# A change to a kernel

A Trainium2 kernel in raw Bass. Each change is traced through the code before it is run; then its result is given, and at the end why.

## The kernel

This version passes the check below. Parts that the changes do not touch are left out, as marked.

~~~python
from contextlib import ExitStack
import numpy as np
import concourse.bass as bass
from concourse import mybir
F32 = mybir.dt.float32
F16 = mybir.dt.float16
I32 = mybir.dt.int32
ALU = mybir.AluOpType
ACT = mybir.ActivationFunctionType
AX = mybir.AxisListType
P = 128
BATCH, SEQ, HID = 4, 512, 1024
TOK = BATCH * SEQ
HEADS, KV_HEADS = 32, 8
HD = HID // HEADS
PER_KV = HEADS // KV_HEADS
KV = KV_HEADS * HD
QKV = HID + 2 * KV
KT = HID // P
SEQ_TILES = SEQ // P
CHUNK = 16
BLOCK_CHUNKS = P // CHUNK
N_CHUNKS = SEQ // CHUNK
TOP = 8
INNER = 3584
IC = 256
MLP_CHUNKS = INNER // IC
UNITS = 12
UW = 512
EPS = 1e-5
W_SCALE = 256.0
X1_SCALE = 16.0
MASKED = -30000.0
TAKEN = 3.0e38
TAKEN_OVER = 1.0e38
PARTS = ((0, 0), (0, 1), (1, 0))
X_CREDIT = 8
PROJ_READ_CREDIT = 2
S_CREDIT = 3
ST_CREDIT = 37
EXP_CREDIT = 2
ONE = 1
EDGE_CREDIT = 2
W_SLOTS = 3
STAGE_DMAS = 12
STAGE_COUNT = 16 * STAGE_DMAS
def hold(eng, passed):
    eng.sem_inc(passed, 1)
def host_constants():
    inv = (np.float32(1.0) / np.float32(10000.0) ** (np.arange(0, HD, 2, dtype=np.float32) / np.float32(HD))).astype(np.float32)
    freq = np.arange(SEQ, dtype=np.float32)[:, None] * inv[None, :]
    both = np.concatenate([freq, freq], axis=1).T
    sign = np.where(np.arange(HD) < HD // 2, -1.0, 1.0)[:, None].astype(np.float32)
    unscale = np.float32(1.0 / W_SCALE)
    cos = np.tile(np.cos(both) * unscale, (PER_KV, 1))
    sin = np.tile(np.sin(both) * sign * unscale, (PER_KV, 1))
# ... lines 57 to 74 left out
def attention(nc, xT, x, wqkvT, woT, rotary, const16, const32, x1):
    with ExitStack() as ctx:
        sb = lambda name, shape, dt: ctx.enter_context(nc.sbuf_tensor(name, shape, dt))
        sem = lambda name: ctx.enter_context(nc.semaphore(name))
        wqkv = [sb(f"wqkv{p}", [P, KT, QKV], F16) for p in range(2)]
        wo = [sb(f"wo{p}", [P, KT, HID], F16) for p in range(2)]
# ... lines 81 to 87 left out
        ot = [sb(f"ot{p}", [P, KV_HEADS, SEQ], F16) for p in range(2)]
# ... lines 89 to 115 left out
        bank = [ctx.enter_context(nc.psum_tensor(f"bank{i}", [P, 512], F32)) for i in range(8)]
# ... lines 117 to 119 left out
        ident = c16[:, 0:P]
# ... lines 121 to 127 left out
        w_lo = sem("w_lo")
# ... lines 129 to 131 left out
        proj_done = sem("proj_done")
# ... lines 133 to 151 left out
        ot_done = sem("ot_done")
# ... lines 153 to 160 left out
        def batches(eng, body):
            with eng.Fori(0, BATCH - 1) as b:
                body(b, True)
            body(BATCH - 1, False)
        K0, Q0, Q1, K1, V0, Q2, HEAD = 0, 1, 2, 3, 4, 8, 9
        BODY_QUERIES = KV_HEADS - 3
        PROJ = HEAD + BODY_QUERIES + 2 * SEQ_TILES
        ROPES = 10
        QUERY_ROPE = (1, 2, 4, 5, 6, 7, 8, 9)
        HEAD_ROPE = {K0: 0, Q0: 1, Q1: 2, K1: 3, Q2: 4}
        def body_tiles(b):
            return b * PROJ + HEAD
        def next_head(b):
            return body_tiles(b) + BODY_QUERIES
        def head_bank(i, first):
            return bank[5] if (i % 2 == 0 if first else i < V0 or i % 2 == 1) else bank[3]
        def output_bank(n):
            return bank[5] if n % 2 == 0 else bank[3]
        BESIDE_OUTPUT = {0: (0, 1, 2), 2: (3, 4, 5), 3: (6, 7, 8), 5: (9, 10)}
        S_UNITS = [(0, range(4)), (1, range(2)), (1, range(2, 4))] + [(i, range(j, j + 1)) for i in (2, 3) for j in range(4)]
        GROUP_S = len(S_UNITS)
        PIECES = (((0, 0),), ((0, 1), (384, 3)), ((0, 2),))
        PIECE_AT, PIECE_N = (0, 512, 1024), (512, 512, 256)
        KEY_AT = (0, 512, 1024, 512 + 384)
        GROUP_ST = PER_KV * len(PIECES)
        def x_tile(kt):
            return xin[:, kt, :] if kt < 4 else y[:, (kt - 4) // 2, (kt % 2) * SEQ:(kt % 2 + 1) * SEQ]
        block = ctx.enter_context(nc.Block())
        @block.sync
        def _(sp):
# ... lines 191 to 195 left out
            def load_x(b):
                sp.wait_ge(x_lo, b * KT + KT)
                hold(sp, passed)
                for kt in range(KT):
                    sp.dma_start(x_tile(kt), xT[b, kt * P:(kt + 1) * P, :]).then_inc(x_loaded[kt], 16)
# ... lines 201 to 220 left out
            def send_first(b, first):
                send(b, 0, None, 0, first)
                send(b, 1, 0, None)
                send(b, 2, 1, None)
            def send_second(b, first):
                send(b, 3, None, 1, first)
                send(b, 4, 2, None)
            send_first(0, True)
            send_second(0, True)
            def batch(b, more):
# ... lines 231 to 247 left out
                for t in range(SEQ_TILES):
                    s = t % 2
                    sp.wait_ge(y_done, b * SEQ_TILES + t + 1)
                    hold(sp, passed)
                    sp.dma_start(x1[b, t * P:(t + 1) * P, :], y[:, s, :]).then_inc(y_stored[s], 16)
# ... lines 253 to 260 left out
        def _(pool):
            pool.sem_inc(st_done, ST_CREDIT)
            pool.sem_inc(bias_turned, ONE)
            pool.sem_inc(pv_done, ONE)
            pool.sem_inc(ot_done, ONE)
            pool.sem_inc(edge_done, EDGE_CREDIT)
            for s in range(2):
                pool.sem_inc(stage_sent[s], STAGE_COUNT)
                pool.sem_inc(y_stored[s], 16)
            nc.gpsimd.memset(power[:, :], -0.5).then_inc(pool_set, 1)
            nc.gpsimd.memset(ones[:, :], 1.0).then_inc(pool_set, 1)
            nc.gpsimd.memset(zero[:, :], 0.0).then_inc(pool_set, 1)
            nc.gpsimd.memset(bias[:, :, :, :], 0.0).then_inc(pool_set, 1)
            pool.wait_ge(pool_set, 4)
            def rotate(b, n, tile):
                pool.wait_ge(proj_read, tile + 1 + PROJ_READ_CREDIT)
                nc.gpsimd.tensor_tensor(r_sin[:, :], r_sin[:, :], rot[:, 1, :], ALU.mult).then_inc(sin_done, 1)
                pool.wait_ge(sin_done, b * ROPES + n + 1)
                nc.gpsimd.tensor_tensor(r_out[:, :], r_cos[:, :], r_sin[:, :], ALU.add).then_inc(rotated, 1)
                pool.wait_ge(rot_hi, b * ROPES + n + 1)
                nc.gpsimd.tensor_tensor(stage[:, n % 2, 1, :], r_out[:, :], stage[:, n % 2, 0, :], ALU.subtract).then_inc(stage_full, 1)
            def edges(b, g, i):
                pool.wait_ge(edge_ready, b * (2 * KV_HEADS) + 2 * g + i - 1)
                pool.wait_ge(st_done, b * (KV_HEADS * GROUP_ST) + (g - 1) * GROUP_ST + ST_CREDIT)
                nc.gpsimd.tensor_tensor(edge_diag[:, g % 2, i - 2, :, :], ident.unsqueeze(1).broadcast_to([P, PER_KV, P]),
                                        edge[:, i % 2, :].unsqueeze(2).broadcast_to([P, PER_KV, P]), ALU.mult).then_inc(edge_done, 1)
            for i in (K0, Q0, Q1, K1, Q2):
                rotate(0, HEAD_ROPE[i], i)
            for i in (2, 3):
                edges(0, 0, i)
            def batch(b, more):
                def low(g):
                    pool.wait_ge(o_done, b * KV_HEADS + g + 1)
                    nc.gpsimd.tensor_tensor(ot[1][:, g, :], o_norm[:, :], ot[0][:, g, :], ALU.subtract).then_inc(ot_done, 1)
                def norm_power(t):
                    s = t % 2
                    pool.wait_ge(var_done, b * SEQ_TILES + t + 1)
                    nc.gpsimd.tensor_tensor(rstd[:, s:s + 1], var_eps[:, s:s + 1], power[:, :], ALU.pow).then_inc(rstd_done, 1)
                for g in range(KV_HEADS):
                    if g:
                        low(g - 1)
                    if g + 1 < KV_HEADS:
                        for i in (2, 3):
                            edges(b, g + 1, i)
                    if g < BODY_QUERIES:
                        rotate(b, QUERY_ROPE[g + 3], body_tiles(b) + g)
                    elif more:
                        i = (K0, Q0, Q1)[g - BODY_QUERIES]
                        rotate(b + 1, HEAD_ROPE[i], next_head(b) + i)
                if more:
                    rotate(b + 1, HEAD_ROPE[K1], next_head(b) + K1)
                low(KV_HEADS - 1)
                if more:
                    rotate(b + 1, HEAD_ROPE[Q2], next_head(b) + Q2)
                for t in range(SEQ_TILES):
                    norm_power(t)
                    if more and t < 2:
                        edges(b + 1, 0, t + 2)
            batches(pool, batch)
        @block.scalar
        def _(act):
            def split_x(b):
                for kt in range(KT):
                    act.wait_ge(x_loaded[kt], b * 16 + 16)
                    nc.scalar.activation(xs[0][:, kt, :], x_tile(kt), ACT.Copy).then_inc(x_hi, 1)
            act.sem_inc(exp_done, EXP_CREDIT)
            split_x(0)
            for u in range(2 * KT):
                kt, s = u % KT, u % W_SLOTS
                w16 = wqkv[0] if u < KT else wo[0]
                act.wait_ge(w_loaded[s], 16 * (u // W_SLOTS + 1))
                nc.scalar.activation(w16[:, kt, :], w_in[:, s * QKV:s * QKV + w16.shape[2]], ACT.Copy, scale=W_SCALE).then_inc(w_hi, 1)
            def rotated_hi(b, n):
                act.wait_ge(rotated, b * ROPES + n + 1)
                act.wait_ge(stage_sent[n % 2], b * (ROPES // 2 * STAGE_COUNT) + (n // 2 + 1) * STAGE_COUNT)
                nc.scalar.activation(stage[:, n % 2, 0, :], r_out[:, :], ACT.Copy).then_inc(rot_hi, 1)
            for n in range(5):
                rotated_hi(0, n)
            def batch(b, more):
                for g in range(KV_HEADS):
                    slot = g % 4
                    act.wait_ge(bias_turned, b * (2 * KV_HEADS) + 2 * g + 1 + ONE)
                    nc.scalar.activation(q_stack[96:128, slot, 0:2, :], bias_t[0][96:128, :].rearrange("p (j n) -> p j n", j=2),
                                         ACT.Copy).then_inc(bias_in_a, 1)
                    act.wait_ge(pv_done, b * KV_HEADS + g + ONE)
                    for j in range(PER_KV):
                        for k in range(len(PIECES)):
                            u = j * len(PIECES) + k
                            act.wait_ge(st_done, b * (KV_HEADS * GROUP_ST) + g * GROUP_ST + u + 1 + ST_CREDIT)
                            nc.scalar.activation(probs[:, j, PIECE_AT[k]:PIECE_AT[k] + PIECE_N[k]], st_bank[u % 2][:, 0:PIECE_N[k]],
                                                 ACT.Exp, scale=float(HD) ** -0.5).then_inc(exp_done, 1)
                    if g < BODY_QUERIES:
                        rotated_hi(b, QUERY_ROPE[g + 3])
                    elif more:
                        rotated_hi(b + 1, g - BODY_QUERIES)
                    if more and g == BODY_QUERIES - 1:
                        act.wait_ge(proj_done, next_head(b))
                        split_x(b + 1)
                if more:
                    rotated_hi(b + 1, HEAD_ROPE[K1])
                    rotated_hi(b + 1, HEAD_ROPE[Q2])
            batches(act, batch)
        @block.tensor
        def _(pe):
            def product(out, lhs, rhs, n):
                def one(i):
                    kt, (a, c) = i // 3, PARTS[i % 3]
                    return nc.tensor.matmul(out, lhs(a, kt), rhs(c, kt), start=(i == 0), stop=(i == 3 * KT - 1))
                return [lambda i=i: one(i) for i in range(n)]
            pe.wait_ge(const_in, 48)
            pe.wait_ge(indicator_in, 16 * KV_HEADS)
            pe.wait_ge(pool_set, 4)
            pe.wait_ge(w_lo, KT)
            def proj_room(tile, back):
                pe.wait_ge(proj_read, tile - back + 1 + PROJ_READ_CREDIT)
            def column_tile(to, c):
                return product(to[:, :], lambda a, kt: wqkv[a][:, kt, c * P:(c + 1) * P], lambda a, kt: xs[a][:, kt, :], 3 * KT)
            def head_tile(i, first):
                to = head_bank(i, first)
                if V0 <= i < V0 + SEQ_TILES:
                    t = i - V0
                    return product(to[:, 0:KV], lambda a, kt: xs[a][:, kt, t * P:(t + 1) * P],
                                   lambda a, kt: wqkv[a][:, kt, HID + KV:QKV], 3 * KT)
                return column_tile(to, {K0: KT, K1: KT + 1, Q0: 0, Q1: 1, Q2: 2}[i])
            def scores(b, g, u):
                i, heads = S_UNITS[u]
                pe.wait_ge(s_read, b * (KV_HEADS * GROUP_S) + g * GROUP_S + u + (S_CREDIT if g == 0 and u == 0 else 1))
                n, out = P * (i + 1), s_bank[(g * GROUP_S + u) % 3]
                for k, j in enumerate(heads):
                    nc.tensor.matmul(out[:, k * n:(k + 1) * n], q_stack[0:96, g % 4, j, P * i:n], k_stack[0:96, g, 0:n],
                                     start=(k == 0), stop=True, skip_group_check=True)
                    last = nc.tensor.matmul(out[:, (k + 1) * n - P:(k + 1) * n], ident, causal_qk, start=False, stop=True,
                                            skip_group_check=True)
                last.then_inc(s_done, 1)
            def begin_scores(b, g):
                for n in ((0, 1) if g == 0 else (QUERY_ROPE[g],)):
                    pe.wait_ge(stage_sent[n % 2], b * (ROPES // 2 * STAGE_COUNT) + (n // 2 + 2) * STAGE_COUNT)
            def run(passes, tile, back, beside=(), every=4, b=None):
                beside = list(beside)
                proj_room(tile, back)
                for k, f in enumerate(passes):
                    last = f()
                    if k == len(passes) - 1:
                        last.then_inc(proj_done, 1)
                    if k % every == every - 1 and beside:
                        scores(b, 0, beside.pop(0))
# ... lines 407 to 413 left out
            def batch(b, more):
                def values(g):
                    calls = []
                    for kb in range(SEQ_TILES):
                        for bank_, lhs in ((o_bank, v[:, kb, HD * g:HD * (g + 1)]), (sum_bank, ones[:, :])):
                            def one(kb=kb, bank_=bank_, lhs=lhs):
                                for j in range(PER_KV):
                                    last = nc.tensor.matmul(bank_[32 * j:32 * j + 32, P * kb:SEQ], lhs,
                                                            probs[:, j, KEY_AT[kb]:KEY_AT[kb] + SEQ - P * kb],
                                                            start=(kb == 0), stop=True, skip_group_check=True)
                                return last
                            calls.append(one)
                    return calls
                def scores_by_key(g, j, k):
                    u = j * len(PIECES) + k
                    pe.wait_ge(exp_done, b * (KV_HEADS * GROUP_ST) + g * GROUP_ST + u - 1 + EXP_CREDIT)
                    out = st_bank[u % 2]
                    for at, kb in PIECES[k]:
                        nc.tensor.matmul(out[:, at:at + SEQ - P * kb], k_stack[:, g, P * kb:P * (kb + 1)],
                                         q_stack[:, g % 4, j, P * kb:SEQ], start=(at == 0), stop=True, skip_group_check=True)
                        last = nc.tensor.matmul(out[:, at:at + P], ident, causal_kq, start=False, stop=True, skip_group_check=True)
                        if kb in (1, 2):
                            last = nc.tensor.matmul(out[:, at + P:at + 2 * P], same_chunk, edge_diag[:, g % 2, kb - 1, j, :],
                                                    start=False, stop=True, skip_group_check=True)
                    last.then_inc(st_done, 1)
                def begin_values(g):
                    pe.wait_ge(exp_done, b * (KV_HEADS * GROUP_ST) + (g + 1) * GROUP_ST + EXP_CREDIT)
                    pe.wait_ge(o_read, b * KV_HEADS + g + ONE)
                for g in range(KV_HEADS):
                    if g < BODY_QUERIES:
# ... lines 444 to 451 left out
                    def scores_ahead(n):
                        for _ in range(n):
                            if ahead:
                                u = ahead.pop(0)
                                if u == 0:
                                    begin_scores(b, g + 1)
                                scores(b, g + 1, u)
                    scores_ahead(2)
                    pe.wait_ge(bias_done, b * (KV_HEADS * SEQ_TILES) + SEQ_TILES * (g + 1))
                    pe.wait_ge(exp_done, b * (KV_HEADS * GROUP_ST) + g * GROUP_ST + EXP_CREDIT)
                    if g == 0:
                        pe.wait_ge(proj_read, body_tiles(b) + PROJ_READ_CREDIT)
                    for k in range(2):
                        for jj in range(2):
                            for i in range(SEQ_TILES):
                                at = jj * SEQ + i * P
                                last = nc.tensor.transpose(bias_t[k][96:128, at:at + P], bias[:, i, 2 * k + jj, :], ident)
                        last.then_inc(bias_turned, 1)
                    if value:
                        begin_values(g - 1)
                        for n, f in enumerate(value):
                            last = f()
                            if n == len(value) - 1:
                                last.then_inc(pv_done, 1)
                            if n in (3, 7):
                                scores_ahead(1)
# ... lines 478 to 483 left out
                        proj_room(tile, 1)
                    for u in range(GROUP_ST):
                        scores_by_key(g, *divmod(u, len(PIECES)))
                        for f in project[2 * u:2 * u + 2]:
                            last = f()
                        if project and u == GROUP_ST - 1:
                            last.then_inc(proj_done, 1)
                        if u % 3 != 2:
                            scores_ahead(1)
                    scores_ahead(GROUP_S)
                if more:
                    run(head_tile(K1, False), next_head(b) + K1, 1)
                begin_values(KV_HEADS - 1)
                for f in values(KV_HEADS - 1):
                    last = f()
                last.then_inc(pv_done, 1)
                if more:
                    for i in range(V0, HEAD):
                        run(head_tile(i, False), next_head(b) + i, 2)
                    begin_scores(b + 1, 0)
                pe.wait_ge(w_lo, 2 * KT)
                pe.wait_ge(ot_done, b * KV_HEADS + KV_HEADS + ONE)
                outputs = next_head(b) + (HEAD if more else 0)
                for n in range(2 * SEQ_TILES):
                    t, h = divmod(n, 2)
                    run(product(output_bank(n)[:, :], lambda a, kt: ot[a][:, kt, t * P:(t + 1) * P],
                                lambda a, kt: wo[a][:, kt, h * 512:(h + 1) * 512], 3 * KT),
                        outputs + n, 1 if n == 0 else 2, BESIDE_OUTPUT.get(n, ()) if more else (), 6, b + 1)
            batches(pe, batch)
        @block.vector
        def _(dve):
            def split_x(b):
                for kt in range(KT):
                    dve.wait_ge(x_hi, b * KT + kt + 1)
                    nc.vector.tensor_tensor(xs[1][:, kt, :], x_tile(kt), xs[0][:, kt, :], ALU.subtract).then_inc(x_lo, 1)
            dve.sem_inc(x_lo, X_CREDIT)
            split_x(0)
            for u in range(2 * KT):
                kt, s = u % KT, u % W_SLOTS
                w16 = wqkv if u < KT else wo
                w32 = w_in[:, s * QKV:s * QKV + w16[0].shape[2]]
                dve.wait_ge(w_hi, u + 1)
                nc.vector.scalar_tensor_tensor(out=w16[1][:, kt, :], in0=w32, scalar=W_SCALE, in1=w16[0][:, kt, :],
                                               op0=ALU.mult, op1=ALU.subtract).then_inc(w_lo, 1)
            dve.sem_inc(proj_read, PROJ_READ_CREDIT)
            dve.sem_inc(s_read, S_CREDIT)
# ... lines 530 to 533 left out
            def step(ins):
                steps[0] += 1
                ins.then_inc(dve_step, 1)
            def stepped():
                dve.wait_ge(dve_step, steps[1] + steps[0])
            def rotate(b, n, number, from_bank):
                tile = from_bank[:, :]
                dve.wait_ge(proj_done, number + 1)
                if not (isinstance(b, int) and b * ROPES + n == 0):
                    dve.wait_ge(rotated, b * ROPES + n)
                nc.vector.tensor_tensor(r_cos[:, :], tile, rot[:, 0, :], ALU.mult)
                nc.vector.stream_shuffle(out=r_sin[:, :], in_=tile, mask=[(i + HD // 2) % HD for i in range(HD)]).then_inc(proj_read, 1)
            def row_tile(b, g, i):
# ... lines 547 to 581 left out
                if i == 0:
                    dve.wait_ge(bias_turned, b * (2 * KV_HEADS) + 2 * g + ONE)
                nc.vector.tensor_tensor(bias[:, i, :, 0:n], source, row_max, ALU.subtract).then_inc(bias_done, 1)
            def normalise(b, g):
                dve.wait_ge(pv_done, b * KV_HEADS + g + 1 + ONE)
                step(nc.vector.transpose(sum_turned[:, :], sum_bank[:, :]))
                stepped()
# ... lines 589 to 591 left out
                stepped()
                dve.wait_ge(ot_done, b * KV_HEADS + g + ONE)
                nc.vector.tensor_tensor(o_norm[:, :], o_bank[:, :], row_inv[:, :], ALU.mult).then_inc(o_read, 1)
                dve.wait_ge(o_read, b * KV_HEADS + g + 1 + ONE)
                if g == 0:
                    dve.wait_ge(proj_done, body_tiles(b))
                nc.vector.tensor_copy(ot[0][:, g, :], o_norm[:, :]).then_inc(o_done, 1)
            def take_values(b, t, number, from_bank):
                dve.wait_ge(proj_done, number + 1)
                if t == 0:
                    dve.wait_ge(pv_done, b * KV_HEADS + ONE)
                nc.vector.tensor_copy(v[:, t, :], from_bank[:, 0:KV]).then_inc(proj_read, 1)
            for i in (K0, Q0, Q1, K1):
# ... lines 605 to 613 left out
            def batch(b, more):
                steps[0], steps[1] = 0, b * DVE_STEPS + DVE_GROUP_STEPS
                for g in range(KV_HEADS):
                    ahead = g + 1 < KV_HEADS
                    if ahead:
                        row_tile(b, g + 1, 0)
                    dve.wait_ge(bias_turned, b * (2 * KV_HEADS) + 2 * g + 2 + ONE)
                    nc.vector.tensor_copy(q_stack[96:128, g % 4, 2:4, :], bias_t[1][96:128, :].rearrange("p (j n) -> p j n", j=2)).then_inc(bias_in_d, 1)
                    if more and g == BODY_QUERIES:
# ... lines 623 to 643 left out
                def add_residual(t):
                    s = t % 2
                    dve.wait_ge(y_loaded[s], b * 32 + 16 * (t // 2 + 1))
                    for h in range(2):
                        n = 2 * t + h
                        half = y[:, s, h * 512:(h + 1) * 512]
                        dve.wait_ge(proj_done, outputs + n + 1)
                        nc.vector.scalar_tensor_tensor(out=half, in0=output_bank(n)[:, :], scalar=1.0 / (W_SCALE * W_SCALE), in1=half,
                                                       op0=ALU.mult, op1=ALU.add).then_inc(proj_read, 1)
                        dve.wait_ge(proj_read, outputs + n + 1 + PROJ_READ_CREDIT)
                        step(nc.vector.bn_stats(stats[:, s, h, :], half))
                    stepped()
# ... lines 656 to 659 left out
                def norm(t):
                    s = t % 2
                    dve.wait_ge(rstd_done, b * SEQ_TILES + t + 1)
                    nc.vector.tensor_scalar(y[:, s, :], y[:, s, :], mean_var[:, s, 0:1], rstd[:, s:s + 1], ALU.subtract,
                                            ALU.mult).then_inc(y_done, 1)
                if more:
                    row_tile(b + 1, 0, 0)
# ... lines 667 to 681 left out
DVE_GROUP_STEPS = 4 * 1 + 2 * 2
DVE_STEPS = KV_HEADS * DVE_GROUP_STEPS + KV_HEADS * 3 + SEQ_TILES * 3
def mlp(nc, x1, w_units, z_units, s_units, ident32, out):
    with ExitStack() as ctx:
        sb = lambda name, shape, dt: ctx.enter_context(nc.sbuf_tensor(name, shape, dt))
        sem = lambda name: ctx.enter_context(nc.semaphore(name))
        TILES = TOK // P
        TT = TOK // 512
        x1s = [sb(f"x1s{p}", [P, KT, TOK], F16) for p in range(2)]
        acc = sb("acc", [P, TILES, HID], F32)
        wset = [[sb(f"wset{s}{p}", [P, UNITS, UW], F16) for p in range(2)] for s in range(2)]
        w_raw = sb("w_raw", [P, 2, UW], I32)
        rows = sb("rows", [P, UW], F32)
        z_all = sb("z_all", [P, 2, UW], I32)
        s_all = sb("s_all", [P, 2, UW], F32)
        silu = sb("silu", [P, 2, 512], F32)
        hidden = sb("hidden", [P, 2, 512], F32)
        hs = [sb(f"hs{p}", [P, 2, 2, 512], F16) for p in range(2)]
        ident = hidden[:, 0, 0:P]
        stats = sb("stats2", [P, 4, 2, 6], F32)
        mean_var = sb("mean_var2", [P, 4, 2], F32)
        var_eps = sb("var_eps2", [P, 4], F32)
        rstd = sb("rstd2", [P, 4], F32)
        power = sb("power2", [P, 4], F32)
        bank = [ctx.enter_context(nc.psum_tensor(f"mbank{i}", [P, 512], F32)) for i in range(8)]
        gate_bank, up_bank, down_bank = bank[0:4:2], bank[1:4:2], bank[4:8]
        ident_in = sem("ident_in")
        acc_in = [sem(f"acc_in{k}") for k in range(TT)]
        turned = sem("turned")
        turned_hi = sem("turned_hi")
        turned_read = sem("turned_read")
# ... lines 713 to 723 left out
        down_done = sem("down_done")
        acc_done = sem("acc_done")
# ... lines 726 to 728 left out
        out_done = sem("out_done")
        stored = sem("stored")
        power_set = sem("power_set")
        passed = sem("passed2")
        DOWN_CREDIT = 33
        TILE_DOWNS = 8
        CHUNK_DOWNS = TT * TILE_DOWNS
        GLUS = 2 * TT
        PAIRS = MLP_CHUNKS // 2
        x1_rows = x1.rearrange("b (t p) h -> p (b t) h", p=P)
        out_rows = out.rearrange("b (t p) h -> p (b t) h", p=P)
        def pairs(eng, body):
            with eng.Fori(0, PAIRS - 1) as i:
                body(i * 2, 0, True)
                body(i * 2 + 1, 1, True)
            body(MLP_CHUNKS - 2, 0, True)
            body(MLP_CHUNKS - 1, 1, False)
        ORDER = (("glu", 0), ("glu", 1), ("down", 0), ("glu", 2), ("down", 1), ("glu", 3), ("down", 2), ("down", 3))
        BEHIND = {("glu", 0): (0, 1), ("glu", 1): (2, 3), ("down", 0): (4,), ("glu", 2): (5, 6), ("down", 1): (7,),
                  ("glu", 3): (8, 9), ("down", 2): (10,), ("down", 3): (11,)}
        block = ctx.enter_context(nc.Block())
        @block.sync
        def _(sp):
            def load_unit(c, k):
                s = k % 2
                sp.wait_ge(unit_lo, c * UNITS + k + 1)
                hold(sp, passed)
                sp.dma_start(w_raw[:, s, :], w_units[c, k]).then_inc(unit_in[s], 16)
                sp.dma_start(rows[64 * s:64 * s + 1, :], z_units[c, k:k + 1, :].bitcast(F32)).then_inc(unit_in[s], 16)
                sp.dma_start(rows[64 * s + 32:64 * s + 33, :], s_units[c, k:k + 1, :]).then_inc(unit_in[s], 16)
            sp.dma_start(ident, ident32).then_inc(ident_in, 16)
            for k in range(TT):
                sp.dma_start(acc[:, 4 * k:4 * k + 4, :], x1_rows[:, 4 * k:4 * k + 4, :]).then_inc(acc_in[k], 16)
            with sp.Fori(0, MLP_CHUNKS) as c:
                for k in range(UNITS):
                    load_unit(c, k)
            for t in range(TILES):
                sp.wait_ge(out_done, t + 1)
                sp.dma_start(out_rows[:, t, :], acc[:, t, :]).then_inc(stored, 16)
            sp.wait_ge(stored, 16 * TILES)
        @block.gpsimd
        def _(pool):
            pool.sem_inc(down_done, DOWN_CREDIT)
            nc.gpsimd.memset(power[:, :], -0.5).then_inc(power_set, 1)
            with pool.Fori(0, MLP_CHUNKS) as c:
                for k in range(UNITS):
                    s = k % 2
                    pool.wait_ge(unit_in[s], c * (48 * UNITS // 2) + 48 * (k // 2 + 1))
                    pool.wait_ge(scaled, c * UNITS + k + 1)
                    hold(pool, passed)
                    nc.gpsimd.partition_broadcast(z_all[:, s, :], rows[64 * s:64 * s + 1, :].bitcast(I32), channels=P).then_inc(spread, 1)
                    nc.gpsimd.partition_broadcast(s_all[:, s, :], rows[64 * s + 32:64 * s + 33, :], channels=P).then_inc(spread, 1)
            pool.wait_ge(power_set, 1)
            for k in range(TT):
                pool.wait_ge(var_done, k + 1)
                nc.gpsimd.tensor_tensor(rstd[:, :], var_eps[:, :], power[:, :], ALU.pow).then_inc(rstd_done, 1)
        @block.scalar
        def _(act):
            act.sem_inc(glu_done, 2)
            def unit_high(c, s, k):
                if k == 0:
                    act.wait_ge(down_done, c * CHUNK_DOWNS + 1)
                act.wait_ge(scaled, c * UNITS + k + 1 + 2)
                nc.scalar.activation(wset[s][0][:, k, :], w_raw[:, k % 2, :].bitcast(F32), ACT.Copy).then_inc(unit_hi, 1)
            for k in range(UNITS):
                unit_high(0, 0, k)
            for r in range(2 * TILES):
                t, h = divmod(r, 2)
                act.wait_ge(turned, r + 1)
                nc.scalar.activation(x1s[0][:, 4 * h:4 * h + 4, t * P:(t + 1) * P], down_bank[r % 4][:, :].rearrange("p (k t) -> p k t", k=4),
                                     ACT.Copy, scale=X1_SCALE).then_inc(turned_hi, 1)
            def chunk(c, s, more):
                for kind, tt in ORDER:
                    behind = BEHIND[kind, tt] if more else ()
                    if kind == "glu":
                        for j in range(2):
                            n = 2 * tt + j
                            act.wait_ge(gu_done, c * GLUS + n + 1)
                            act.wait_ge(glu_done, c * GLUS + n + 1)
                            nc.scalar.activation(silu[:, j, :], gate_bank[j][:, :], ACT.Silu, scale=1.0 / (W_SCALE * X1_SCALE)).then_inc(silu_done, 1)
                            act.wait_ge(glu_done, c * GLUS + n + 1 + 2)
                            act.wait_ge(down_done, c * CHUNK_DOWNS + TILE_DOWNS * (tt - 1) + DOWN_CREDIT)
                            nc.scalar.activation(hs[0][:, tt % 2, j, :], hidden[:, j, :], ACT.Copy).then_inc(h_hi, 1)
                            if behind:
                                unit_high(c + 1, 1 - s, behind[j])
                    elif behind:
                        unit_high(c + 1, 1 - s, behind[0])
            pairs(act, chunk)
        @block.tensor
        def _(pe):
            pe.wait_ge(ident_in, 16)
            for r in range(2 * TILES):
                t, h = divmod(r, 2)
                if r % 8 == 0:
                    pe.wait_ge(acc_in[r // 8], 16)
                if r >= 4:
                    pe.wait_ge(turned_read, r - 3)
                for k in range(4):
                    last = nc.tensor.transpose(down_bank[r % 4][:, k * P:(k + 1) * P], acc[:, t, (4 * h + k) * P:(4 * h + k + 1) * P], ident)
                last.then_inc(turned, 1)
            pe.wait_ge(turned_read, 2 * TILES)
            def chunk(c, s, more):
                for kind, tt in ORDER:
                    if kind == "glu":
                        for j in range(2):
                            n = 2 * tt + j
                            if n == 0:
                                pe.wait_ge(unit_lo, c * UNITS + 8 + 2)
                            pe.wait_ge(glu_done, c * GLUS + n + 1)
                            for first, to in ((0, gate_bank), (4, up_bank)):
                                for i in range(3 * KT):
                                    kt, (a, x) = i // 3, PARTS[i % 3]
                                    last = nc.tensor.matmul(to[j][:, :], wset[s][a][:, first + kt // 2, (kt % 2) * IC + j * P:(kt % 2) * IC + (j + 1) * P],
                                                            x1s[x][:, kt, 512 * tt:512 * (tt + 1)], start=(i == 0), stop=(i == 3 * KT - 1))
                            last.then_inc(gu_done, 1)
                    else:
                        if tt == 0:
                            pe.wait_ge(unit_lo, c * UNITS + UNITS + 2)
                        pe.wait_ge(h_lo, c * GLUS + 2 * tt + 2)
                        for m in range(TILE_DOWNS):
                            tl, h = divmod(m, 2)
                            pe.wait_ge(acc_done, c * CHUNK_DOWNS + TILE_DOWNS * tt + m + 1)
                            for i in range(6):
                                j, (a, w) = i // 3, PARTS[i % 3]
                                last = nc.tensor.matmul(down_bank[m % 4][:, :], hs[a][:, tt % 2, j, tl * P:(tl + 1) * P],
                                                        wset[s][w][:, 8 + 2 * j + h, :], start=(i == 0), stop=(i == 5))
                            last.then_inc(down_done, 1)
            pairs(pe, chunk)
        @block.vector
        def _(dve):
            dve.sem_inc(unit_lo, 2)
            dve.sem_inc(scaled, 2)
            dve.sem_inc(acc_done, 4)
            def unit_scale(c, k):
                s = k % 2
                raw, w = w_raw[:, s, :], w_raw[:, s, :].bitcast(F32)
                dve.wait_ge(spread, c * (2 * UNITS) + 2 * k + 2)
                dve.wait_ge(unit_in[s], c * (48 * UNITS // 2) + 48 * (k // 2 + 1))
                nc.vector.tensor_tensor(w, raw, z_all[:, s, :], ALU.subtract).then_inc(centred, 1)
                dve.wait_ge(centred, c * UNITS + k + 1)
                nc.vector.scalar_tensor_tensor(out=w, in0=w, scalar=W_SCALE, in1=s_all[:, s, :], op0=ALU.mult, op1=ALU.mult).then_inc(scaled, 1)
            def unit_low(c, s, k):
                dve.wait_ge(unit_hi, c * UNITS + k + 1)
                nc.vector.tensor_tensor(wset[s][1][:, k, :], w_raw[:, k % 2, :].bitcast(F32), wset[s][0][:, k, :], ALU.subtract).then_inc(unit_lo, 1)
            for k in range(UNITS):
                unit_scale(0, k)
                if k:
                    unit_low(0, 0, k - 1)
            unit_low(0, 0, UNITS - 1)
            for r in range(2 * TILES):
                t, h = divmod(r, 2)
                dve.wait_ge(turned_hi, r + 1)
                nc.vector.scalar_tensor_tensor(out=x1s[1][:, 4 * h:4 * h + 4, t * P:(t + 1) * P],
                                               in0=down_bank[r % 4][:, :].rearrange("p (k t) -> p k t", k=4), scalar=X1_SCALE,
                                               in1=x1s[0][:, 4 * h:4 * h + 4, t * P:(t + 1) * P], op0=ALU.mult,
                                               op1=ALU.subtract).then_inc(turned_read, 1)
            def chunk(c, s, more):
                for kind, tt in ORDER:
                    behind = BEHIND[kind, tt] if more else ()
                    if kind == "glu":
                        for j in range(2):
                            n = 2 * tt + j
                            dve.wait_ge(silu_done, c * GLUS + n + 1)
                            nc.vector.scalar_tensor_tensor(out=hidden[:, j, :], in0=up_bank[j][:, :], scalar=1.0 / (W_SCALE * X1_SCALE),
                                                           in1=silu[:, j, :], op0=ALU.mult, op1=ALU.mult).then_inc(glu_done, 1)
                            if behind:
                                unit_scale(c + 1, behind[j])
                            dve.wait_ge(h_hi, c * GLUS + n + 1)
                            nc.vector.tensor_tensor(hs[1][:, tt % 2, j, :], hidden[:, j, :], hs[0][:, tt % 2, j, :],
                                                    ALU.subtract).then_inc(h_lo, 1)
                            if behind:
                                unit_low(c + 1, 1 - s, behind[j])
                    else:
                        for m in range(TILE_DOWNS):
                            tl, h = divmod(m, 2)
                            part = acc[:, 4 * tt + tl, 512 * h:512 * (h + 1)]
                            dve.wait_ge(down_done, c * CHUNK_DOWNS + TILE_DOWNS * tt + m + 1 + DOWN_CREDIT)
                            nc.vector.scalar_tensor_tensor(out=part, in0=down_bank[m % 4][:, :], scalar=1.0 / W_SCALE, in1=part,
                                                           op0=ALU.mult, op1=ALU.add).then_inc(acc_done, 1)
                            if behind and m == 2:
                                unit_scale(c + 1, behind[0])
                            if behind and m == 5:
                                unit_low(c + 1, 1 - s, behind[0])
                        if not more:
                            norm(c, tt)
            def norm(c, tt):
                dve.wait_ge(acc_done, c * CHUNK_DOWNS + TILE_DOWNS * (tt + 1) + 4)
                for t in range(4):
                    for h in range(2):
                        nc.vector.bn_stats(stats[:, t, h, :], acc[:, 4 * tt + t, 512 * h:512 * (h + 1)]).then_inc(stats_done, 1)
                dve.wait_ge(stats_done, 16 * tt + 8)
                for t in range(4):
                    nc.vector.bn_aggr(mean_var[:, t, :], stats[:, t, :, :].rearrange("p a b -> p (a b)")).then_inc(stats_done, 2)
                dve.wait_ge(stats_done, 16 * tt + 16)
                nc.vector.tensor_scalar(var_eps[:, :], mean_var[:, :, 1], EPS, None, ALU.add).then_inc(var_done, 1)
                dve.wait_ge(rstd_done, tt + 1)
                for t in range(4):
                    nc.vector.tensor_scalar(acc[:, 4 * tt + t, :], acc[:, 4 * tt + t, :], mean_var[:, t, 0:1], rstd[:, t:t + 1],
                                            ALU.subtract, ALU.mult).then_inc(out_done, 1)
            pairs(dve, chunk)
_OUT = ((BATCH, SEQ, HID), "float32")
def kernel(**inputs):
# ... lines 931 to 935 left out
    def wide(w):
        return w.reshape(4, 2, P, MLP_CHUNKS, IC).transpose(3, 0, 2, 1, 4).reshape(MLP_CHUNKS, 4, P, UW)
    def wide_rows(z):
        return z.reshape(4, 2, MLP_CHUNKS, IC).transpose(2, 0, 1, 3).reshape(MLP_CHUNKS, 4, UW)
    def tall(w):
        return w.reshape(MLP_CHUNKS, 2, P, 2, UW).transpose(0, 1, 3, 2, 4).reshape(MLP_CHUNKS, 4, P, UW)
    def tall_rows(z):
        return z.reshape(MLP_CHUNKS, 4, UW)
# ... lines 944 to 960 left out
    d_in = {k: nc.dram_tensor(k, a.shape, mybir.dt.from_np(a.dtype), kind="ExternalInput").ap() for k, a in arrays.items()}
    out = nc.dram_tensor("out", _OUT[0], F32, kind="ExternalOutput").ap()
    x1 = nc.dram_tensor("x1", _OUT[0], F32, kind="Internal").ap()
# ... lines 964 to 968 left out
~~~

## The check

Each version is built for the chip and then run in the instruction-level simulator with its race detector on. The run must end, and the outputs must be finite and agree with the reference within bounds. A version can fail by a data race, a semaphore race, a deadlock, NaN or inf, wrong values, a read of memory that it has not written, or a refusal by the build. The simulator fills memory that was never written with NaN and refuses most reads of bytes that still belong to an earlier tile.

## Change 1, to the kernel above

~~~diff
--- before.py
+++ after.py
@@ -493,22 +493,37 @@
                     scores_ahead(GROUP_S)
                 if more:
                     run(head_tile(K1, False), next_head(b) + K1, 1)
+                outputs = next_head(b) + (HEAD if more else 0)
+                def output_passes(n):
+                    t, h = divmod(n, 2)
+                    return product(output_bank(n)[:, :], lambda a, kt: ot[a][:, kt, t * P:(t + 1) * P],
+                                   lambda a, kt: wo[a][:, kt, h * 512:(h + 1) * 512], 3 * KT)
+                early = []
+                pe.wait_ge(w_lo, 2 * KT)
+                if not more:
+                    early = [output_passes(0), output_passes(1)]
+                    proj_room(outputs, 1)
+                    pe.wait_ge(ot_done, b * KV_HEADS + KV_HEADS - 1 + ONE)
+                    for f in early[0][:3 * KT - 3]:
+                        f()
                 begin_values(KV_HEADS - 1)
                 for f in values(KV_HEADS - 1):
                     last = f()
                 last.then_inc(pv_done, 1)
+                if not more:
+                    for f in early[1][:3 * KT - 3]:
+                        f()
                 if more:
                     for i in range(V0, HEAD):
                         run(head_tile(i, False), next_head(b) + i, 2)
                     begin_scores(b + 1, 0)
-                pe.wait_ge(w_lo, 2 * KT)
                 pe.wait_ge(ot_done, b * KV_HEADS + KV_HEADS + ONE)
-                outputs = next_head(b) + (HEAD if more else 0)
-                for n in range(2 * SEQ_TILES):
-                    t, h = divmod(n, 2)
-                    run(product(output_bank(n)[:, :], lambda a, kt: ot[a][:, kt, t * P:(t + 1) * P],
-                                lambda a, kt: wo[a][:, kt, h * 512:(h + 1) * 512], 3 * KT),
-                        outputs + n, 1 if n == 0 else 2, BESIDE_OUTPUT.get(n, ()) if more else (), 6, b + 1)
+                for passes in early:
+                    for f in passes[3 * KT - 3:]:
+                        last = f()
+                    last.then_inc(proj_done, 1)
+                for n in range(len(early), 2 * SEQ_TILES):
+                    run(output_passes(n), outputs + n, 1 if n == 0 else 2, BESIDE_OUTPUT.get(n, ()) if more else (), 6, b + 1)
             batches(pe, batch)
         @block.vector
         def _(dve):
@@ -697,7 +712,7 @@
         silu = sb("silu", [P, 2, 512], F32)
         hidden = sb("hidden", [P, 2, 512], F32)
         hs = [sb(f"hs{p}", [P, 2, 2, 512], F16) for p in range(2)]
-        ident = hidden[:, 0, 0:P]
+        ident = sb("ident", [P, P], F32)[:, :]
         stats = sb("stats2", [P, 4, 2, 6], F32)
         mean_var = sb("mean_var2", [P, 4, 2], F32)
         var_eps = sb("var_eps2", [P, 4], F32)
@@ -738,11 +753,15 @@
         x1_rows = x1.rearrange("b (t p) h -> p (b t) h", p=P)
         out_rows = out.rearrange("b (t p) h -> p (b t) h", p=P)
         def pairs(eng, body):
-            with eng.Fori(0, PAIRS - 1) as i:
+            body(0, 0, True)
+            body(1, 1, True)
+            with eng.Fori(1, PAIRS - 1) as i:
                 body(i * 2, 0, True)
                 body(i * 2 + 1, 1, True)
             body(MLP_CHUNKS - 2, 0, True)
             body(MLP_CHUNKS - 1, 1, False)
+        TURNS = 8
+        TURN_AFTER = {("glu", 0): 1, ("down", 0): 2, ("down", 1): 3}
         ORDER = (("glu", 0), ("glu", 1), ("down", 0), ("glu", 2), ("down", 1), ("glu", 3), ("down", 2), ("down", 3))
         BEHIND = {("glu", 0): (0, 1), ("glu", 1): (2, 3), ("down", 0): (4,), ("glu", 2): (5, 6), ("down", 1): (7,),
                   ("glu", 3): (8, 9), ("down", 2): (10,), ("down", 3): (11,)}
@@ -757,9 +776,12 @@
                 sp.dma_start(rows[64 * s:64 * s + 1, :], z_units[c, k:k + 1, :].bitcast(F32)).then_inc(unit_in[s], 16)
                 sp.dma_start(rows[64 * s + 32:64 * s + 33, :], s_units[c, k:k + 1, :]).then_inc(unit_in[s], 16)
             sp.dma_start(ident, ident32).then_inc(ident_in, 16)
-            for k in range(TT):
-                sp.dma_start(acc[:, 4 * k:4 * k + 4, :], x1_rows[:, 4 * k:4 * k + 4, :]).then_inc(acc_in[k], 16)
-            with sp.Fori(0, MLP_CHUNKS) as c:
+            for k in range(UNITS):
+                load_unit(0, k)
+                if k % 3 == 1:
+                    tt = k // 3
+                    sp.dma_start(acc[:, 4 * tt:4 * tt + 4, :], x1_rows[:, 4 * tt:4 * tt + 4, :]).then_inc(acc_in[tt], 16)
+            with sp.Fori(1, MLP_CHUNKS) as c:
                 for k in range(UNITS):
                     load_unit(c, k)
             for t in range(TILES):
@@ -790,13 +812,15 @@
                     act.wait_ge(down_done, c * CHUNK_DOWNS + 1)
                 act.wait_ge(scaled, c * UNITS + k + 1 + 2)
                 nc.scalar.activation(wset[s][0][:, k, :], w_raw[:, k % 2, :].bitcast(F32), ACT.Copy).then_inc(unit_hi, 1)
+            def turn(tt, k):
+                t, h = 4 * tt + k // 2, k % 2
+                act.wait_ge(turned, tt * TURNS + k + 1)
+                nc.scalar.activation(x1s[0][:, 4 * h:4 * h + 4, t * P:(t + 1) * P], down_bank[k % 4][:, :].rearrange("p (k t) -> p k t", k=4),
+                                     ACT.Copy, scale=X1_SCALE).then_inc(turned_hi, 1)
             for k in range(UNITS):
                 unit_high(0, 0, k)
-            for r in range(2 * TILES):
-                t, h = divmod(r, 2)
-                act.wait_ge(turned, r + 1)
-                nc.scalar.activation(x1s[0][:, 4 * h:4 * h + 4, t * P:(t + 1) * P], down_bank[r % 4][:, :].rearrange("p (k t) -> p k t", k=4),
-                                     ACT.Copy, scale=X1_SCALE).then_inc(turned_hi, 1)
+                if 0 <= k - 2 < TURNS:
+                    turn(0, k - 2)
             def chunk(c, s, more):
                 for kind, tt in ORDER:
                     behind = BEHIND[kind, tt] if more else ()
@@ -813,37 +837,47 @@
                                 unit_high(c + 1, 1 - s, behind[j])
                     elif behind:
                         unit_high(c + 1, 1 - s, behind[0])
+                    if isinstance(c, int) and c == 0 and (kind, tt) in TURN_AFTER:
+                        for k in range(TURNS):
+                            turn(TURN_AFTER[kind, tt], k)
             pairs(act, chunk)
         @block.tensor
         def _(pe):
             pe.wait_ge(ident_in, 16)
-            for r in range(2 * TILES):
-                t, h = divmod(r, 2)
-                if r % 8 == 0:
-                    pe.wait_ge(acc_in[r // 8], 16)
-                if r >= 4:
-                    pe.wait_ge(turned_read, r - 3)
-                for k in range(4):
-                    last = nc.tensor.transpose(down_bank[r % 4][:, k * P:(k + 1) * P], acc[:, t, (4 * h + k) * P:(4 * h + k + 1) * P], ident)
-                last.then_inc(turned, 1)
-            pe.wait_ge(turned_read, 2 * TILES)
+            def turn(tt):
+                pe.wait_ge(acc_in[tt], 16)
+                if tt >= 2:
+                    pe.wait_ge(acc_done, TILE_DOWNS * (tt - 1) + 4)
+                for k in range(TURNS):
+                    t, h = 4 * tt + k // 2, k % 2
+                    if tt * TURNS + k >= 4:
+                        pe.wait_ge(turned_read, tt * TURNS + k - 3)
+                    for q in range(4):
+                        last = nc.tensor.transpose(down_bank[k % 4][:, q * P:(q + 1) * P], acc[:, t, (4 * h + q) * P:(4 * h + q + 1) * P], ident)
+                    last.then_inc(turned, 1)
+            turn(0)
             def chunk(c, s, more):
+                first = isinstance(c, int) and c == 0
                 for kind, tt in ORDER:
                     if kind == "glu":
+                        if first:
+                            pe.wait_ge(turned_read, (tt + 1) * TURNS)
                         for j in range(2):
                             n = 2 * tt + j
                             if n == 0:
                                 pe.wait_ge(unit_lo, c * UNITS + 8 + 2)
                             pe.wait_ge(glu_done, c * GLUS + n + 1)
-                            for first, to in ((0, gate_bank), (4, up_bank)):
+                            for at, to in ((0, gate_bank), (4, up_bank)):
                                 for i in range(3 * KT):
                                     kt, (a, x) = i // 3, PARTS[i % 3]
-                                    last = nc.tensor.matmul(to[j][:, :], wset[s][a][:, first + kt // 2, (kt % 2) * IC + j * P:(kt % 2) * IC + (j + 1) * P],
+                                    last = nc.tensor.matmul(to[j][:, :], wset[s][a][:, at + kt // 2, (kt % 2) * IC + j * P:(kt % 2) * IC + (j + 1) * P],
                                                             x1s[x][:, kt, 512 * tt:512 * (tt + 1)], start=(i == 0), stop=(i == 3 * KT - 1))
                             last.then_inc(gu_done, 1)
                     else:
                         if tt == 0:
                             pe.wait_ge(unit_lo, c * UNITS + UNITS + 2)
+                        if first:
+                            pe.wait_ge(turned_read, min(tt + 2, TT) * TURNS)
                         pe.wait_ge(h_lo, c * GLUS + 2 * tt + 2)
                         for m in range(TILE_DOWNS):
                             tl, h = divmod(m, 2)
@@ -853,6 +887,8 @@
                                 last = nc.tensor.matmul(down_bank[m % 4][:, :], hs[a][:, tt % 2, j, tl * P:(tl + 1) * P],
                                                         wset[s][w][:, 8 + 2 * j + h, :], start=(i == 0), stop=(i == 5))
                             last.then_inc(down_done, 1)
+                    if first and (kind, tt) in TURN_AFTER:
+                        turn(TURN_AFTER[kind, tt])
             pairs(pe, chunk)
         @block.vector
         def _(dve):
@@ -870,18 +906,20 @@
             def unit_low(c, s, k):
                 dve.wait_ge(unit_hi, c * UNITS + k + 1)
                 nc.vector.tensor_tensor(wset[s][1][:, k, :], w_raw[:, k % 2, :].bitcast(F32), wset[s][0][:, k, :], ALU.subtract).then_inc(unit_lo, 1)
+            def turn(tt, k):
+                t, h = 4 * tt + k // 2, k % 2
+                dve.wait_ge(turned_hi, tt * TURNS + k + 1)
+                nc.vector.scalar_tensor_tensor(out=x1s[1][:, 4 * h:4 * h + 4, t * P:(t + 1) * P],
+                                               in0=down_bank[k % 4][:, :].rearrange("p (k t) -> p k t", k=4), scalar=X1_SCALE,
+                                               in1=x1s[0][:, 4 * h:4 * h + 4, t * P:(t + 1) * P], op0=ALU.mult,
+                                               op1=ALU.subtract).then_inc(turned_read, 1)
             for k in range(UNITS):
                 unit_scale(0, k)
+                if 0 <= k - 3 < TURNS:
+                    turn(0, k - 3)
                 if k:
                     unit_low(0, 0, k - 1)
             unit_low(0, 0, UNITS - 1)
-            for r in range(2 * TILES):
-                t, h = divmod(r, 2)
-                dve.wait_ge(turned_hi, r + 1)
-                nc.vector.scalar_tensor_tensor(out=x1s[1][:, 4 * h:4 * h + 4, t * P:(t + 1) * P],
-                                               in0=down_bank[r % 4][:, :].rearrange("p (k t) -> p k t", k=4), scalar=X1_SCALE,
-                                               in1=x1s[0][:, 4 * h:4 * h + 4, t * P:(t + 1) * P], op0=ALU.mult,
-                                               op1=ALU.subtract).then_inc(turned_read, 1)
             def chunk(c, s, more):
                 for kind, tt in ORDER:
                     behind = BEHIND[kind, tt] if more else ()
@@ -911,6 +949,9 @@
                                 unit_low(c + 1, 1 - s, behind[0])
                         if not more:
                             norm(c, tt)
+                    if isinstance(c, int) and c == 0 and (kind, tt) in TURN_AFTER:
+                        for k in range(TURNS):
+                            turn(TURN_AFTER[kind, tt], k)
             def norm(c, tt):
                 dve.wait_ge(acc_done, c * CHUNK_DOWNS + TILE_DOWNS * (tt + 1) + 4)
                 for t in range(4):
~~~

### Trace

1. The hunks in order.
 - Attention, PE: for the last batch, output tiles 0 and 1 start early. They touch banks 5 and 3, `ot`, `wo`, `ot_done`, `proj_read`, `proj_done`; `w_lo` is awaited earlier.
 - `mlp`: `ident` becomes its own [P, P] F32 tensor.
 - `pairs`: chunks 0 and 1 are peeled; `TURNS` and `TURN_AFTER` are added.
 - SP: chunk 0 loads are peeled and the `acc` loads interleaved with them.
 - Act, PE, DVE: the x1 transposes are split into four `turn`s on `down_bank`, `turned`, `turned_hi`, `turned_read`, `acc_in`, `acc_done`.

2. Early output passes. `early[0][:3 * KT - 3]` is 21 matmuls, i=0..20, so kt=0..6. They read `ot[a][:, 0..6, ...]`. Is that written? The wait is `ot_done >= b*8 + 8 - 1 + 1`; with b=3 that is 32. After three batches (24) and the credit (1), 32 means seven `low` calls of this batch, g=0..6. `low(g)` follows `o_done`, which follows the DVE copy into `ot[0][:, g, :]`, so both parts exist. The DVE and Pool writes of g=7 go to other bytes. kt=7 (i=21..23) comes after the full `ot_done` wait (33). Closed.

3. Can that wait hang? `low(6)` needs normalise(6), which needs `pv_done` for group 6, issued by PE inside g=7, before this point. Pool calls `low(6)` at the start of its g=7 trip, where, with `more` false, no rotate intervenes. Nothing printed there needs a later PE instruction. The DVE order around `normalise` is partly left out, but `begin_values(7)` already needed `o_read` of group 6 at this same place.

4. Are the banks free? `proj_room(outputs, 1)` waits `proj_read >= outputs + 2`, meaning every earlier projection tile has been read. Tile 1's original wait, with back=2, is also `outputs + 2`, so its dropped wait is covered. The bank aliases are left out, but uses constrain them. With `more`, K1 writes bank 5 in this very slot, between group 7 and values(7), while Act may still exponentiate. Bank 3 is written by V0 (i=4) right after values(7), while `normalise` reads `o_bank` and `sum_bank`. The new code puts bank 5 before values(7) and bank 3 after it, the same two slots; `begin_values(7)` has awaited every exp of the batch in between.

5. Does interleaving other matmuls break the open groups? The Trainium skill's PSUM page says that `first_mm` clears bits in its own bank × quadrants only. Values go to `o_bank` and `sum_bank`. Could those alias bank 5? K1's bank is read by DVE while values(7) run in batches 0..2, with no wait between, which an alias would make a collision. The groups keep their bits, and the last three passes accumulate.

6. Counts: the two finishing loops increment `proj_done` to outputs+1 and outputs+2 in order; `add_residual` waits outputs+n+1. Tile n=2 uses back 2: `proj_read >= outputs+3`, so tile 0 has left bank 5. `w_lo >= 16` comes from the DVE preamble, which precedes the DVE's batch work; moving the wait up cannot cycle.

7. Space in `mlp`, bytes per partition: x1s 65,536; acc 65,536; wset 49,152; w_raw 4,096; rows 2,048; z_all, s_all, silu, hidden 16,384; hs 8,192; ident 512; small ones 192+32+16+16+16=272. The total is 211,728 against about 212,992. It fits by about 1.2 KiB; a little alignment padding does not use that up. The input names in `kernel` are left out, so a clash with "ident" cannot be checked.

8. `pairs`: PAIRS=7; bodies 0, 1, then i=1..5 gives 2..11, then 12, 13. All fourteen are covered with alternating s. `first` is true only for integer 0. Renaming the inner loop variable to `at` prevents it from overwriting `first`.

9. SP: k%3==1 gives k=1,4,7,10, so tt=0..3. `load_unit(0,10)` waits `unit_lo >= 11`, credit 2 plus lows 0..8. Fori(1, 14) continues, with `unit_in` totals unchanged. Does `acc_in[0]` arrive without a cycle? It follows unit 1, whose wait (2) is met by the credit. Each `acc` slice has its own semaphore.

10. Preamble by hand. DVE k=3: scale 3, `turn(0,0)`, low 2. `turn(0,0)` needs `turned_hi` 1, from Act after `unit_high` 2, which needs scale 2: done. Scale 3 needs load 3, `unit_lo >= 4`, lows 0 and 1: low 1 was at k=2. At k=4, load 4 needs low 2, done at k=3. Middle, k=7: DVE `turn(0,4)` needs PE turn 4, which waits `turned_read >= 1`: done. Last: Act `turn(0,7)` at k=9, DVE at k=10. No cycle.

11. Chunk 0 on PE: glu 0 waits `turned_read >= 8`. `turn(1)` at k=0 waits 8-3=5, already met. Act and DVE reach their `turn(1)` after their own glu 0 work, which includes `unit_scale(1, 0)` and `(1, 1)`; load (1,0) needs `unit_lo >= 13` (low 10), load (1,1) needs 14 (low 11). Both precede the chunk. glu 1 then waits 16, so x1s columns 512..1023 are complete in both parts.

12. Does a transpose overtake down results in the shared banks? Down 0 waits 16 reads, so banks 0..3 are empty. Within it `acc_done >= m+1` with credit 4 frees bank m%4. `turn(2)` waits `acc_done >= 8*1+4 = 12`, all eight down-0 results evacuated. Down 1 follows glu 2's wait of 24; `turn(3)` waits `acc_done >= 20`; down 2 and 3 wait 32. On Act and DVE the `turn` comes after the same ORDER entry as on PE, so semaphore numbers rise in one order.

13. Bank access inside a turn: Act reads after `turned`, DVE after `turned_hi`, PE rewrites after `turned_read` of the turn four back (tt=1, k=4 waits 9). No two engines meet in one bank. DVE's write into `acc` for tile group tt follows `turn(tt)` on DVE, which through `turned_hi` and `turned` follows the PE reads and the DMA.

14. Does the later transposing conflict with `hidden`? Its first write is in glu 0, and turns 1..3 still read the identity; the private `ident` removes that overlap. `silu`, `hs` and `wset` are not touched by turns.

15. Weighing: no fault was found. The riskiest access is the late transposing into `down_bank` between down groups, closed by `pe.wait_ge(acc_done, TILE_DOWNS * (tt - 1) + 4)` and the `turned_read` waits. Next is the open group in bank 5, ordered by `proj_room(outputs, 1)`. What remains is the unseen bank aliases and names. The forecast is a pass.

Verdict before the run: it passes the check (chance of passing: 86 in 100).

### Result

The version passed the check.

## Why change 1 passed

A near version failed with a data race:

~~~text
PsumBankConflict: PSUM bank conflict (core 0): PE WRITE(mbank4) and the earlier DVE READ(mbank4) both use PSUM bank 4, partitions 0-31, and nothing orders them: the earlier instruction is DVE instruction #2036 and engine PE is only synchronized with DVE instructions through #2035.
[cut]
~~~

From that version to this one:

~~~diff
--- before.py
+++ after.py
@@ -868,8 +868,8 @@
                                 pe.wait_ge(unit_lo, c * UNITS + 8 + 2)
                             pe.wait_ge(glu_done, c * GLUS + n + 1)
-                            for first, to in ((0, gate_bank), (4, up_bank)):
+                            for at, to in ((0, gate_bank), (4, up_bank)):
                                 for i in range(3 * KT):
                                     kt, (a, x) = i // 3, PARTS[i % 3]
-                                    last = nc.tensor.matmul(to[j][:, :], wset[s][a][:, first + kt // 2, (kt % 2) * IC + j * P:(kt % 2) * IC + (j + 1) * P],
+                                    last = nc.tensor.matmul(to[j][:, :], wset[s][a][:, at + kt // 2, (kt % 2) * IC + j * P:(kt % 2) * IC + (j + 1) * P],
                                                             x1s[x][:, kt, 512 * tt:512 * (tt + 1)], start=(i == 0), stop=(i == 3 * KT - 1))
                             last.then_inc(gu_done, 1)
~~~

The easiest place to break is the flag `first` in the PE's `chunk`, which the code's Python scoping decides. It gates `turn(TURN_AFTER[kind, tt])` and must stay false after chunk 0. The line `for at, to in ((0, gate_bank), (4, up_bank)):` keeps it so.

The near version has `for first, to in ...`, which leaves `first` at 4 after every glu. PE then emits `turn(1)` in chunk 1 after glu 0, while Act and DVE, gated by `c == 0`, emit none. Its `acc_in` and `turned_read` waits are long met, and `if tt >= 2` skips the `acc_done` wait. PE's last drain wait was in chunk 0's down 3: m=7 waits `acc_done` 32, which with credit 4 means 28 reads, through m=3. DVE's m=4 read of `down_bank[0]`, which is mbank4, stays unordered. That fits #2035 and #2036, if a wait takes no number of its own: only a `dve.wait_ge` lies between the instructions of m=3 and m=4. The message gives the bank but not the source lines, so this pair is likely.

Without the extra turn, chunk 1's next write to that bank is down 0, whose m=0 waits `acc_done` 33: credit 4 plus 29 reads, m=4 included. The PSUM page makes two engines in one bank and quadrant at the same time a collision.

The trace in hindsight. The forecast was right. Step 8 decided it: it noted that the new name `at` keeps the loop from overwriting `first`, which is the very fault of the near version, though it did not follow the consequence into chunk 1. Steps 11 to 13 close the order of chunk 0's turns and down groups. Steps 4 and 5 reasoned about the left-out bank aliases from how K1 and V0 use the same slots, step 3 rested partly on the unseen DVE order around `normalise`, and step 7 left the names in `kernel` open. The pass settles those doubts for the checker only; the chip was not run.

To carry over. When a change adds a flag that gates instructions on one engine, check that no loop variable in the same Python function rebinds it, and if one does, follow the extra instructions into the next iteration's bank waits.
